# A change to a kernel

A Trainium2 kernel in Tile. Each change is traced through the code before it is run; then its result is given, and at the end why.

## The inputs

From the reference program:

~~~python
kernel_name = 'mk_metaformer_d2_conv_nchw128_0a6681'
~~~

The reference program's inputs, by name, type and shape:

~~~text
x: float32 [2, 128, 64, 64]
L0_conv_b1_offw: float32 [2, 128, 1, 1]
L0_conv_b1_offb: float32 [2]
L0_conv_b1_modw: float32 [1, 128, 1, 1]
L0_conv_b1_modb: float32 [1]
L0_conv_b1_regw: float32 [256, 128, 1, 1]
L0_conv_b1_gng: float32 [256]
L0_conv_b1_gnb: float32 [256]
L0_conv_b2_offw: float32 [2, 128, 1, 1]
L0_conv_b2_offb: float32 [2]
L0_conv_b2_modw: float32 [1, 128, 1, 1]
L0_conv_b2_modb: float32 [1]
L0_conv_b2_regw: float32 [256, 128, 1, 1]
L0_conv_b2_gng: float32 [256]
L0_conv_b2_gnb: float32 [256]
L0_conv_b3_offw: float32 [18, 128, 3, 3]
L0_conv_b3_offb: float32 [18]
L0_conv_b3_modw: float32 [9, 128, 3, 3]
L0_conv_b3_modb: float32 [9]
L0_conv_b3_regw: float32 [256, 128, 3, 3]
L0_conv_b3_gng: float32 [256]
L0_conv_b3_gnb: float32 [256]
L0_conv_b4_offw: float32 [98, 128, 7, 7]
L0_conv_b4_offb: float32 [98]
L0_conv_b4_modw: float32 [49, 128, 7, 7]
L0_conv_b4_modb: float32 [49]
L0_conv_b4_regw: float32 [256, 128, 7, 7]
L0_conv_b4_gng: float32 [256]
L0_conv_b4_gnb: float32 [256]
L0_conv_pool_w: float32 [256, 128, 1, 1]
L0_conv_pool_gng: float32 [256]
L0_conv_pool_gnb: float32 [256]
L0_conv_fuse_w: float32 [128, 1280, 1, 1]
L0_conv_fuse_gng: float32 [128]
L0_conv_fuse_gnb: float32 [128]
L0_ffn_router_w: float32 [128, 8]
L0_ffn_router_b: float32 [8]
L0_ffn_expert_w: float32 [8, 128, 128]
L0_ffn_expert_b: float32 [8, 128]
L1_conv_in_proj_w: float32 [512, 128]
L1_conv_dwconv_w: float32 [512, 1, 5, 5]
L1_conv_conv1d_w: float32 [256, 1, 4]
L1_conv_conv1d_b: float32 [256]
L1_conv_x_proj_w: float32 [40, 256]
L1_conv_dt_proj_w: float32 [256, 8]
L1_conv_dt_proj_b: float32 [256]
L1_conv_A_log: float32 [256, 16]
L1_conv_D: float32 [256]
L1_conv_out_proj_w: float32 [128, 256]
L1_conv_ca_fc1_w: float32 [16, 256]
L1_conv_ca_fc2_w: float32 [256, 16]
L1_conv_sa_conv_w: float32 [1, 2, 7]
L1_ffn_gate_w: float32 [64, 128]
L1_ffn_gate_b: float32 [64]
L1_ffn_weight1: float32 [64, 129, 512]
L1_ffn_weight2: float32 [64, 513, 128]
~~~

## The kernel

This version passes the check below. Parts that the changes do not touch are left out, as marked.

~~~python
import functools
from collections import deque
from contextlib import ExitStack
from itertools import chain
import concourse.bass as bass
import concourse.tile as tile
from concourse import mybir
from concourse._compat import with_exitstack
F32 = mybir.dt.float32
I32 = mybir.dt.int32
AF = mybir.ActivationFunctionType
ALU = mybir.AluOpType
AX = mybir.AxisListType
PSUM = bass.MemoryType.PSUM
ET = mybir.EngineType
DRAM = bass.MemoryType.DRAM
P = 128
B = 2
C = 128
H = W = 64
N = H * W
NT = N // P
GT = 4
OT = 2
# ... lines 25 to 27 left out
NG = NT // GT
BRANCH = [(1, 0), (1, 0), (3, 1), (7, 3)]
TAPS = [(j, ky, kx, p) for j, (k, p) in enumerate(BRANCH) for ky in range(k) for kx in range(k)]
NTAP = len(TAPS)
FIRST = [0, 1, 2, 11]
NO = 3 * NTAP
TW = H + 3
E0 = 8
E1 = 64
HID = 512
DS = 16
LC = 512
# ... lines 40 to 55 left out
class Env:
    def __init__(self, tc, ctx, d):
        self.tc, self.nc, self.d = tc, tc.nc, d
        cp = ctx.enter_context(tc.tile_pool(name="const", bufs=1))
        nc = self.nc
        self.ident = cp.tile([P, P], F32, name="ident")
        nc.sync.dma_start(out=self.ident, in_=d["c_ident"])
        self.gm16 = cp.tile([P, P], F32, name="gm16")
        nc.scalar.dma_start(out=self.gm16, in_=d["c_gm16"])
        self.gm8 = cp.tile([P, P], F32, name="gm8")
        nc.scalar.dma_start(out=self.gm8, in_=d["c_gm8"])
        self.zero = cp.tile([P, 512], F32, name="zero")
        nc.vector.memset(self.zero, 0.0)
# ... lines 69 to 74 left out
def token_norm_gen(env, pool, tag, src, dst, eps):
    nc = env.nc
    st = pool.tile([P, GT, 6], F32, name=tag + "_st", tag=tag + "_st")
    mv = pool.tile([P, GT, 2], F32, name=tag + "_mv", tag=tag + "_mv")
    rs = pool.tile([P, GT], F32, name=tag + "_rs", tag=tag + "_rs")
    for j in range(GT):
        nc.vector.bn_stats(st[:, j, :], src[:, j, :])
        nc.vector.bn_aggr(mv[:, j, :], st[:, j, :])
    yield from rstd_gen(nc, rs, mv[:, :, 1], eps)
    for j in range(GT):
        nc.vector.tensor_scalar(
            dst[:, j, :], src[:, j, :], mv[:, j, 0:1], rs[:, j : j + 1], ALU.subtract, ALU.mult
        )
    yield
def token_norm(*args):
    for _ in token_norm_gen(*args):
        pass
def transpose4(nc, ident, ps, srcs):
    for j, s in enumerate(srcs):
        nc.tensor.transpose(ps[:, j, :], s, ident)
def group_coefs_gen(env, pool, pp, mv, gamma, beta, gm, k, eps, tag):
    nc = env.nc
    new = lambda t: pool.tile([P, k], F32, name=f"{tag}_{t}", tag=f"{tag}_{t}")
    m, v, mg, d, sc, sh = (new(t) for t in ("m", "v", "mg", "d", "sc", "sh"))
# ... lines 99 to 101 left out
    for _ in range(4):
# ... lines 103 to 105 left out
    nc.vector.tensor_tensor(d, d, d, ALU.mult)
    nc.vector.tensor_tensor(d, d, mv[:, :, 1], ALU.add)
    nc.tensor.matmul(ps[:, 1, :], gm, d, start=True, stop=True)
    for _ in range(4):
# ... lines 110 to 113 left out
    nc.vector.tensor_tensor(sc, v, gamma, ALU.mult)
    nc.vector.tensor_tensor(d, mg, sc, ALU.mult)
    nc.vector.tensor_tensor(sh, beta, d, ALU.subtract)
    return sc, sh
class Side:
    def __init__(self):
        self.todo = deque()
    def add(self, *gens):
        self.todo.extend(gens)
    def step(self):
        while self.todo:
            try:
                return next(self.todo[0]) or SMALL
            except StopIteration:
                self.todo.popleft()
        return 0.0
    def drain(self):
        while self.todo:
            self.step()
def mixed(gens, n):
    todo, live = deque(gens), deque()
    while todo or live:
        if todo and len(live) < n:
            live.append(todo.popleft())
        gen = live.popleft()
        try:
            weight = next(gen)
            live.append(gen)
# ... lines 142 to 154 stand in the diff
        self.gn = wp.tile([P, 2, 10], F32, name="gn")
        self.gnf = wp.tile([P, 2], F32, name="gnf")
        self.stats = [wp.tile([P, 8, NG, 6], F32, name=f"stats{b}") for b in range(B)]
        self.xm = [wp.tile([P, 1], F32, name=f"xm{b}") for b in range(B)]
        self.table = [self.dp.tile([TW * TW, 4 * C], F32, name=f"table{b}", tag=f"table{b}") for b in range(B)]
        self.yd = [self.dp.tile([8, P, N], F32, name=f"yd{b}", tag=f"yd{b}") for b in range(B)]
        self.xp = [self.dp.tile([P, H + 6, W + 6], F32, name=f"xp{b}", tag=f"xp{b}") for b in range(B)]
        self.fd = [self.dp.tile([P, N], F32, name=f"fd{b}", tag=f"fd{b}") for b in range(B)]
        dram = lambda name, shape, dt: self.dp.tile(shape, dt, name=name, tag=name)
        self.w4d = {(1, g): dram(f"w4d{g}", [P, GT, NTAP, 4], F32) for g in range(NG)}
        self.idxd = {(1, g): dram(f"idxd{g}", [P, GT, NTAP], I32) for g in range(NG)}
        self.normed = set()
    def open_offsets(self, pool):
        wp = pool("l0a", 1)
        self.wa = wp.tile([P, 5, 10, 147], F32, name="wa")
        self.wb = wp.tile([P, 5, 5, 147], F32, name="wb")
        self.wc = wp.tile([P, 5, 5, NO], F32, name="wc")
        self.obias = wp.tile([P, NO], F32, name="obias")
        self.base = wp.tile([P, 4, NTAP], F32, name="base")
        self.xd = wp.tile([P, 3, XR, XC], F32, name="xd")
        self.yd0 = wp.tile([P, 3, 7, XC], F32, name="yd0")
        self.yd1 = wp.tile([P, 3, 6, XC], F32, name="yd1")
        self.padc = [wp.tile([P, 8, W + 6], F32, name=f"padc{i}") for i in range(2)]
        self.xsum = wp.tile([P, NG], F32, name="xsum")
        self.sp = pool("l0n", 1)
        self.op = pool("l0o", 1)
    def load_weights(self):
# ... lines 182 to 190 left out
        for r, at in ((0, 0), (2, 26)):
# ... lines 192 to 196 left out
        base, row = d["c_base"], OT * 2 * NTAP
        for il in range(4):
            own = self.base[il * 32 : (il + 1) * 32]
            at = base.offset + (il % 2) * 2 * NTAP
            load(own[:, 0:2, :], bass.AP(base.tensor, at, [[0, 32], [W * row, 2], [1, NTAP]]))
            at = base.offset + NTAP
            load(own[:, 2:4, :], bass.AP(base.tensor, at, [[2 * row, 32], [row, 2], [1, NTAP]]))
# ... lines 204 to 226 left out
        self.env.nc.sync.dma_start(out=self.regw[c], in_=self.env.d["regw"][:, c * CH : (c + 1) * CH, :])
    def zero_table(self, b):
        nc, z = self.env.nc, self.env.zero
        flat = self.table[b].rearrange("r e -> (r e)")
        n = TW * 4 * C // P
        for y in (0, TW - 2):
            to = flat[y * P * n : (y + 2) * P * n].rearrange("(t p n) -> p t n", t=2, p=P)
            nc.sync.dma_start(out=to, in_=z[:, :n].unsqueeze(1).to_broadcast([P, 2, n]))
        yield
        to = bass.AP(flat.tensor, flat.offset + (2 * TW - 2) * 4 * C, [[TW * 4 * C, H], [4 * C, 4], [1, 4 * C]])
        nc.sync.dma_start(out=to, in_=z[:H, :].unsqueeze(1).to_broadcast([H, 4, 4 * C]))
        yield
        for y in (0, 3 + H):
            nc.sync.dma_start(
                out=self.xp[b][:, y : y + 3, :], in_=z[:, : 3 * (W + 6)].rearrange("p (y x) -> p y x", y=3)
            )
    def norm(self, b, pp, tag):
        yield from self.zero_table(b)
        yield from mixed([self.norm_group(b, g, self.sp, pp, tag, slack=2) for g in range(NG)], 2)
        yield from self.norm_end(b)
    def norm_group(self, b, g, sp, pp, tag, xc=None, xn=None, slack=0):
        env, nc = self.env, self.env.nc
        tab = self.table[b].rearrange("(y x) e -> y x e", x=TW)
        xp = self.xp[b]
        if xc is None:
            xc = sp.tile([P, 512], F32, name=f"xc{g % 2}")
# ... lines 253 to 255 left out
        pt = pp.tile([P, GT, P], F32, name="nrm_pt", tag=tag)
        transpose4(nc, env.ident, pt, [xc[:, j * P : (j + 1) * P] for j in range(GT)])
        if xn is None:
            xn = sp.tile([P, GT, C], F32, name=f"xn{g % 2}")
        nc.scalar.copy(xn, pt)
        for _ in range(2 + slack):
            yield
        yield from token_norm_gen(env, sp, f"n0{g % 2}" if slack else "n0", xn, xn, 1e-6)
        pb = pp.tile([P, GT, P], F32, name="pad_pt", tag=tag)
        transpose4(nc, env.ident, pb, [xn[:, j, :] for j in range(GT)])
        at = self.padc[g % 2][:, :, 3 : 3 + W]
# ... lines 267 to 277 left out
        for _ in range(2 + slack):
# ... lines 279 to 281 left out
    def norm_end(self, b):
        nc = self.env.nc
        xm = self.xm[b]
# ... lines 285 to 288 left out
    def offset_stream(self, runs, ahead=None):
        nc = self.env.nc
        arith = iter(())
        todo = deque()
        def piece():
            nonlocal arith
            if todo:
                wait, fs = todo[0]
                if wait:
                    todo[0] = wait - 1, fs
# ... lines 299 to 307 left out
        for b, g, dst in runs:
# ... lines 309 to 322 left out
            run = {}
# ... lines 324 to 326 left out
            for fill in FILLS:
                self.p_f.rotate(-1)
                po = self.p_f[0].tile([P, 2, NO], F32, name="po")
# ... lines 330 to 345 left out
        for _ in arith:
# ... lines 347 to 350 left out
        self.env.nc.sync.dma_start(out=stage, in_=self.xp[b][:, y0 : y0 + XR, :])
# ... lines 352 to 378 left out
    def products(self, po, name, wins):
# ... lines 380 to 392 left out
        taps.sort(key=lambda t: -rank(*t[2:]))
        todo = []
# ... lines 395 to 408 left out
    def combine(self, fill, po, run, g, idx, w4, store):
        nc = self.env.nc
        two = lambda ap: ap.unsqueeze(1).to_broadcast([P, 2, NO])
        add = lambda out, x, y: nc.vector.tensor_tensor(out, x, y, ALU.add)
# ... lines 413 to 416 left out
        def new(other):
            run["raw"] = self.op.tile([P, OT, NO], F32, name="raw")
            add(run["raw"], run["to"], two(other))
        def first():
            run["to"] = self.op.tile([P, OT, NO], F32, name="to")
# ... lines 422 to 436 left out
    def corners(self, y0, py, raw, idx, w4, store):
        nc, sp = self.env.nc, self.op
        yxm = sp.tile([P, 3, OT, NTAP], F32, name="yxm")
        for i, (k, _) in enumerate(BRANCH):
# ... lines 441 to 475 left out
        row = sp.tile([P, n], F32, name="row")
# ... lines 477 to 500 left out
    def run(self, build, after):
        env, tc, nc = self.env, self.env.tc, self.env.nc
        pools = lambda ctx: lambda name, bufs, **kw: ctx.enter_context(tc.tile_pool(name=name, bufs=bufs, **kw))
        with ExitStack() as ctx:
# ... lines 505 to 510 left out
            first = ctx.enter_context(ExitStack())
# ... lines 512 to 518 left out
            with (
                tc.tile_pool(name="nrm", bufs=3) as sp,
                tc.tile_pool(name="nrmp", bufs=4, space=PSUM) as pp,
            ):
# ... lines 523 to 528 left out
                xn = self.vp.tile([P, GT, 4 * C], F32, name="v")
# ... lines 530 to 557 left out
            def more():
# ... lines 559 to 561 left out
            conv, rest = Side(), Side()
# ... lines 563 to 575 left out
            conv.drain()
# ... lines 577 to 579 left out
            side = ctx.enter_context(tc.tile_pool(name="l0ps", bufs=2, space=PSUM))
            rest.add(after(0, side))
            cur = self.load_group(1, 0)
            for g in range(NG):
                nxt = self.load_group(1, g + 1) if g + 1 < NG else None
                self.sample(1, g, *cur, conv, rest, 2, lambda: nxt)
# ... lines 586 to 600 left out
    def sample(self, b, g, idx, w4, conv, rest, pace, after):
        env, nc = self.env, self.env.nc
# ... lines 603 to 616 left out
        if not self.held:
            self.held.append(fetch(idx, 0))
        for br, (k, _) in enumerate(BRANCH):
            for t in range(FIRST[br], FIRST[br] + k * k):
# ... lines 621 to 624 left out
                if t + 1 < NTAP:
                    self.held.append(fetch(idx, t + 1))
                elif after():
                    self.held.append(fetch(after()[0], 0))
                v = self.held.popleft()
                v4 = v.rearrange("p j (q c) -> p j q c", q=4)
                w = pw[:, :, tw, :].unsqueeze(3).to_broadcast([P, GT, 4, C])
                nc.vector.tensor_tensor(v4, v4, w, ALU.mult)
# ... lines 633 to 635 left out
                pt = self.p_t.tile([P, GT, P], F32, name="pst")
                transpose4(nc, env.ident, pt, [v4[:, j, 0, :] for j in range(GT)])
                st = self.stp.tile([P, 512], F32, name="st", bufs=3)
                nc.scalar.copy(st, pt.rearrange("p j t -> p (j t)"))
                self.late.append(functools.partial(self.product, b, g, br, t, st))
                if len(self.late) > 2:
                    self.late.popleft()()
# ... lines 643 to 646 left out
                conv.step()
                for _ in range(pace):
                    rest.step()
    def product(self, b, g, br, t, st):
        nc = self.env.nc
        self.made[b] += 1
        first, last = t == FIRST[br], t == FIRST[br] + BRANCH[br][0] ** 2 - 1
        if first:
            self.out = [self.p_o.tile([P, 512], F32, name="out") for _ in range(2)]
        for half in range(2):
            nc.tensor.matmul(
# ... lines 658 to 660 left out
                start=first,
                stop=last,
            )
        c = t // CH
        if t % CH == CH - 1 and not (b == B - 1 and g == NG - 1 and c + 3 >= NCH):
            self.pending.append((4, functools.partial(self.load_chunk, (c + 3) % NCH)))
        if last:
            for half in range(2):
                r = 2 * br + half
                ys = self.stp.tile([P, 512], F32, name="ys", bufs=4)
# ... lines 671 to 679 stand in the diff
        nc.sync.dma_start(out=fw, in_=d["fuse_w"])
        nc.sync.dma_start(out=pw, in_=d["pool_w"])
        mv = fp.tile([P, 10, 2], F32, name="mv")
        while self.made[b] < NG * NTAP or self.pending:
            yield
        for i in range(8):
            nc.vector.bn_aggr(mv[:, i, :], stats[:, i, :, :])
            if i % 4 == 3:
# ... lines 688 to 690 left out
        for half in range(2):
            nc.tensor.matmul(px[:, half : half + 1], pw[:, half * P : (half + 1) * P], xm, start=True, stop=True)
        nc.vector.tensor_copy(mv[:, 8:10, 0], px)
        yield
        coefs = group_coefs_gen(env, fp, pp, mv, self.gn[:, 0, :], self.gn[:, 1, :], env.gm16, 10, 1e-5, "ga")
        sc, sh = yield from coefs
        x5 = fp.tile([P, 2], F32, name="x5")
        nc.vector.tensor_tensor(x5, mv[:, 8:10, 0], sc[:, 8:10], ALU.mult)
        nc.vector.tensor_tensor(x5, x5, sh[:, 8:10], ALU.add)
# ... lines 700 to 704 left out
        fv = fp.tile([P, 1], F32, name="fv")
        nc.vector.tensor_copy(fv, pf)
        yield
        nk = N // cs
        fst = fp.tile([P, nk, 6], F32, name="fst")
        def fetch(g):
            if g < nk:
                ycs[g] = sp.tile([P, 8, cs], F32, name="yc", bufs=2)
                cut = slice(g * cs, (g + 1) * cs)
                nc.sync.dma_start(out=ycs[g], in_=self.yd[b][:, :, cut].rearrange("r p t -> p r t"))
        ycs = {}
        fetch(0)
        for _ in range(3):
            yield
        held = deque()
        for g in range(nk):
            cut = slice(g * cs, (g + 1) * cs)
            yc = ycs.pop(g)
            fetch(g + 1)
            po = ps([P, cs], "pfo")
            for i in range(10):
                if i >= 2:
                    nc.tensor.matmul(po, fw[:, i - 2, :], yc[:, i - 2, :], start=i == 2, stop=i == 9)
                if i < 8:
                    nc.scalar.activation(
# ... lines 730 to 736 stand in the diff
            nc.scalar.activation(fa[:, :cs], po, AF.Identity, bias=fv)
            nc.scalar.dma_start(out=self.fd[b][:, cut], in_=fa[:, :cs])
            held.append(functools.partial(nc.vector.bn_stats, fst[:, g, :], fa[:, :cs]))
        for _ in range(2):
            for _ in range(4):
                yield
            held.popleft()()
        fmv = fp.tile([P, 1, 2], F32, name="fmv")
# ... lines 745 to 771 stand in the diff
        self.eb = wp.tile([E0, C], F32, name="eb")
        self.tri = wp.tile([P, E0, E0], F32, name="tri")
        nc.sync.dma_start(out=self.rw, in_=d["router_w"])
        nc.sync.dma_start(out=self.rb, in_=d["router_b"].partition_broadcast(P))
# ... lines 776 to 810 stand in the diff
        nc.scalar.activation(lg, lg, AF.Exp)
        yield
        yield
        nc.vector.tensor_reduce(s1, lg, AX.X, ALU.add)
        nc.vector.reciprocal(s1, s1)
        nc.vector.tensor_tensor(lg, lg, s1.unsqueeze(2).to_broadcast([P, GT, E0]), ALU.mult)
        mine = lg.unsqueeze(3).to_broadcast(big)
        other = lg.unsqueeze(2).to_broadcast(big)
# ... lines 819 to 823 left out
        nc.vector.tensor_tensor(eq, eq, self.tri.unsqueeze(1).to_broadcast(big), ALU.mult)
        nc.vector.tensor_tensor(gt, gt, eq, ALU.add)
        rank = sp.tile([P, GT, E0], F32, name="rank")
        nc.vector.tensor_reduce(rank, gt, AX.X, ALU.add)
        yield
        gate = sp.tile([P, GT, E0], F32, name="gate")
        nc.vector.scalar_tensor_tensor(gate, rank, 1.5, lg, ALU.is_lt, ALU.mult)
        nc.vector.tensor_reduce(s1, gate, AX.X, ALU.add)
# ... lines 832 to 872 stand in the diff
NPATCH = NI * NJ
NPOS = PH * PW
CG = 64
SMALL = 0.11
TB = 1
AHEAD = 3
BCB = 5
def view(ap, offset, dims):
    return bass.AP(ap.tensor, ap.offset + offset, [list(ap.ap[0])] + [list(x) for x in dims])
def position_matrices(env, pos):
    nc, w = env.nc, env.d["dwconv_w"]
    n = KP * NPOS * CG
    flat = pos.rearrange("o p s c -> o p (s c)")
    for o in range(512 // CG):
        for at in range(0, NPOS * CG, 512):
            nc.sync.dma_start(out=flat[o, :, at : at + 512], in_=env.zero[:KP, :512])
            if at % 1024:
                yield
    for t in range(25):
        dy, dx = divmod(t, 5)
        for o in range(512 // CG):
            to = bass.AP(
                pos.tensor,
                pos.offset + o * n + (dy * (PW + 4) + dx) * NPOS * CG,
                [[((PW + 4) * NPOS + PW) * CG, PH], [(NPOS + 1) * CG, PW], [1, CG]],
            )
            src = w[t : t + 1, o * CG : (o + 1) * CG].unsqueeze(1).to_broadcast([1, PW, CG])
            nc.sync.dma_start(out=to, in_=src.to_broadcast([PH, PW, CG]))
            yield
class L1Conv:
    def __init__(self, env, dp, wp, x2, x3):
# ... lines 904 to 910 stand in the diff
            t = wp.tile(shape, F32, name="w_" + name)
            nc.sync.dma_start(out=t, in_=d[name] if src is None else src)
            return t
        self.c1w = load("conv1d_w", [P, 2, 4])
        self.c1b = load("conv1d_b", [P, 2])
        self.xpw = load("x_proj_w", [P, 2, 40])
        self.dtb = load("dt_proj_b", [P, 2])
        self.A = load("A_log", [P, 2, DS])
# ... lines 919 to 923 left out
        self.sqb = wp.tile([P, len(SQUARES)], F32, name="sqb")
        for i, (_, t, _) in enumerate(SQUARES):
            nc.vector.memset(self.sqb[:, i : i + 1], t)
        nc.scalar.activation(self.A, self.A, AF.Exp)
        nc.vector.tensor_scalar(self.A, self.A, -1.0, None, ALU.mult)
        self.xsd = [self.dp.tile([256, 3 + N], F32, name=f"xsd{b}", tag=f"xsd{b}") for b in range(B)]
        self.zsd = [self.dp.tile([256, N], F32, name=f"zsd{b}", tag=f"zsd{b}") for b in range(B)]
        self.att = [self.dp.tile([2, N + 6], F32, name=f"att{b}", tag=f"att{b}") for b in range(B)]
        self.sad = [self.dp.tile([1, N], F32, name=f"sad{b}", tag=f"sad{b}") for b in range(B)]
        self.w1 = [wp.tile([P, 2, 4], F32, name=f"w1_{b}") for b in range(B)]
        for b in range(B):
            for h in range(2):
                nc.sync.dma_start(out=self.xsd[b][h * P : (h + 1) * P, 0:3], in_=self.env.zero[:, 0:3])
            for s in range(2):
# ... lines 938 to 943 stand in the diff
        held = deque()
        def later(*todo):
            held.append(todo)
            if len(held) > 2:
                for f in held.popleft():
                    f()
        def last():
            while held:
                for f in held.popleft():
                    f()
                yield 0.3
            yield
# ... lines 956 to 968 stand in the diff
            ch = o * CG % yg
            if ch == 0:
                Y = sp.tile([NPATCH, NPOS, yg], F32, name="Y", bufs=1)
            tm = sp.tile([KP, NPOS, CG], F32, name="tm", bufs=TB)
            nc.sync.dma_start(out=tm, in_=self.pos[o])
            X = sp.tile([KP, CG, NPATCH], F32, name="X", bufs=1)
            own = ipw[:, o * CG : (o + 1) * CG]
            for p0 in range(0, NPATCH, 8):
                ps = bank([KP, 8, CG], "ps1")
                for k in range(8):
                    i, j = divmod(p0 + k, NJ)
                    patch = hs[:, j, PH * i : PH * i + PH + 4, :].rearrange("p y x -> p (y x)")
                    nc.tensor.matmul(ps[:, k, :], patch, own, start=True, stop=True)
                later(copy(X[:, :, p0 : p0 + 8], ps.rearrange("p k c -> p c k")))
                yield 0.65
            yield from last()
            for c0 in range(0, CG, 8):
                ps = bank([NPATCH, 8, NPOS], "ps2")
# ... lines 987 to 990 left out
                later(copy(Y[:, :, ch + c0 : ch + c0 + 8], ps.rearrange("p c s -> p s c")))
                yield 0.45
            yield from last()
# ... lines 994 to 996 left out
            for py in range(PH):
                img = sp.tile([yg, NI, W], F32, name="img", tag="io", bufs=3)
                at = (o + 1) * CG % 256 or 256
                ch = slice(at - yg, at)
                dst = self.xsd[b][ch, 3:] if x_half else self.zsd[b][ch, :]
                dst = dst.rearrange("c (i y x) -> c y i x", y=PH, x=W)[:, py, :, :]
                for x0, nx in ((0, 4), (4, 2)):
                    ps = bank([yg, nx, NPATCH], "ps3")
                    for x in range(nx):
                        nc.tensor.transpose(ps[:, x, :], Y[:, py * PW + x0 + x, :], env.ident[:NPATCH, :NPATCH])
                    nj = NJ if x0 + nx <= W - PW * (NJ - 1) else NJ - 1
                    to = view(img, x0, [(W, NI), (PW, nj), (1, nx)])
                    todo = [copy(to, ps.rearrange("p x (i j) -> p i j x", j=NJ)[:, :, 0:nj, :])]
                    if x0:
                        todo.append(functools.partial(nc.sync.dma_start, out=dst, in_=img))
                    later(*todo)
                    if x0 or b == B - 1:
                        yield 0.45
            yield from last()
            if not x_half:
                nc.vector.tensor_reduce(zst[:, 0, (o - 4) * CG // yg, :], Y, AX.X, ALU.add)
                yield
# ... lines 1019 to 1034 stand in the diff
        nc.scalar.copy(
            hs[:, 1:NJ, rows, 0:PW].rearrange("p j y x -> p y j x"),
# ... lines 1037 to 1042 stand in the diff
        nc = self.env.nc
        xs = sp.tile([P, 512], F32, name="xst", tag="io", bufs=3)
        nc.sync.dma_start(out=xs, in_=self.xsd[b][half * P : (half + 1) * P, 3 + g * 512 : 3 + (g + 1) * 512])
        for _ in range(3):
            yield
        nc.vector.tensor_reduce(st[:, half, 0, g : g + 1], xs, AX.X, ALU.add)
        nc.vector.tensor_reduce(st[:, half, 1, g : g + 1], xs, AX.X, ALU.max)
        yield
    def channel_attention(self, b, sp, bank):
        nc = self.env.nc
        st = sp.tile([P, 2, 2, NG], F32, name="st8", bufs=1)
        yield from mixed([self.channel_stats(b, h, g, st, sp) for h in range(2) for g in range(NG)], 2)
        one = lambda shape, name: sp.tile(shape, F32, name=name, bufs=1)
        amp = one([P, 2, 2], "amp")
        for half in range(2):
            nc.vector.tensor_reduce(amp[:, half, 0:1], st[:, half, 0, :], AX.X, ALU.add)
            nc.vector.tensor_reduce(amp[:, half, 1:2], st[:, half, 1, :], AX.X, ALU.max)
            nc.vector.tensor_scalar(amp[:, half, 0:1], amp[:, half, 0:1], 1.0 / N, None, ALU.mult)
        yield
        p1 = bank([16, 2], "p1")
# ... lines 1063 to 1066 left out
        nc.vector.tensor_tensor(r2, r1, p1, ALU.mult)
        yield
        p2 = bank([P, 2, 2], "p2")
# ... lines 1070 to 1074 left out
        nc.vector.tensor_tensor(self.w1[b], self.c1w, ca.unsqueeze(2).to_broadcast([P, 2, 4]), ALU.mult)
        yield
    def position_attention(self, b, zst, sp, bank):
# ... lines 1078 to 1081 left out
        nc.vector.tensor_scalar(zz[:, 0, :], zz[:, 0, :], 1.0 / 256, None, ALU.mult)
        yield
        att = self.att[b]
        last = W - PW * (NJ - 1)
        for s in range(2):
            img = att[s, 3 : 3 + N].rearrange("(i y x) -> i y x", y=PH, x=W)
            for i in range(NI):
                src = zz[NJ * i : NJ * (i + 1), s, :].rearrange("p (y x) -> p y x", x=PW)
                nc.sync.dma_start(
                    out=img[i, :, 0 : W - last].rearrange("y (j x) -> j y x", x=PW), in_=src[0 : NJ - 1, :, :]
                )
                nc.sync.dma_start(out=img[i, :, W - last :].unsqueeze(0), in_=src[NJ - 1 : NJ, :, 0:last])
                if i % 2:
                    yield
        for _ in range(6):
            yield 0.25
        yield from mixed([self.position_weights(b, g, sp, bank) for g in range(NG)], 3)
    def position_weights(self, b, g, sp, bank):
        nc, att = self.env.nc, self.att[b]
        sh = sp.tile([14, 512], F32, name="sh14", tag="io", bufs=3)
        for s in range(2):
            nc.sync.dma_start(
                out=sh[7 * s : 7 * s + 7, :],
                in_=bass.AP(att.tensor, att.offset + s * (N + 6) + g * 512, [[1, 7], [1, 512]]),
# ... lines 1106 to 1108 left out
        pa = bank([1, 512], "pa")
        nc.tensor.matmul(pa, self.saw, sh, start=True, stop=True)
        row = sp.tile([1, 512], F32, name="row", tag="io", bufs=3)
        nc.scalar.activation(row, pa, AF.Sigmoid)
        nc.sync.dma_start(out=self.sad[b][:, g * 512 : (g + 1) * 512], in_=row)
        yield
    def prepare(self, b, k, sp, pp, res):
        env, nc = self.env, self.env.nc
        l0 = k * LC
        bank = lambda shape, name: pp.tile(shape, F32, name=name, tag="m")
        wk = lambda name: sp.tile([P, 2, LC], F32, name=name, tag="wk", bufs=5)
        xc = sp.tile([P, 2, LC + 3], F32, name="xc", bufs=1)
        nc.sync.dma_start(
            out=xc, in_=self.xsd[b].rearrange("(h p) l -> p h l", p=P)[:, :, l0 : l0 + LC + 3]
# ... lines 1123 to 1135 left out
        for h in halves:
            bias = self.c1b[:, h : h + 1]
# ... lines 1138 to 1183 left out
        nc.scalar.activation(e, e, AF.Exp, scale=-1.0)
# ... lines 1185 to 1189 left out
        for i, (sc, _, add) in enumerate(SQUARES):
# ... lines 1191 to 1206 left out
    def scan(self, sp, ps, pp, rest, ahead):
        env, nc = self.env, self.env.nc
# ... lines 1209 to 1214 left out
        NK = N // LC
# ... lines 1216 to 1218 left out
        gen, res = nxt(0)
        for _ in gen:
            pass
        units = [(k, n, half) for k in range(B * NK) for n in range(DS) for half in range(2)]
# ... lines 1223 to 1241 left out
        adds, py = deque(), {}
        def add(k, half, by, what, first, last):
            if first:
                py[k, half] = ps.tile([P, LC], F32, name=f"py{half}", tag=f"py{half}", bufs=1)
# ... lines 1246 to 1253 left out
        side, keep, credit = Side(), None, 0
        for u, (k, n, half) in enumerate(units):
# ... lines 1256 to 1258 left out
            last = n == DS - 2 and half == 0
# ... lines 1260 to 1277 left out
            sc = sp.tile([P, LC], F32, name="sc", bufs=6)
            nc.vector.tensor_tensor(sc, s, bc[:, 1, :], ALU.mult)
            keep = state[:, half, n : n + 1], s[:, LC - 1 : LC]
# ... lines 1281 to 1292 left out
        for _ in project(B * NK - 1):
            pass
    def project(self, b, k, py, ys, sp, pp):
        nc = self.env.nc
        xr = sp.tile([P, GT, C], F32, name="xr", bufs=1)
# ... lines 1298 to 1303 left out
        po = pp.tile([P, GT, P], F32, name="po", tag="m")
# ... lines 1305 to 1319 left out
    def run(self, after, ahead):
        tc = self.env.tc
        with (
            tc.tile_pool(name="scs", bufs=2) as sp,
            tc.tile_pool(name="scp", bufs=2, space=PSUM) as ps,
            tc.tile_pool(name="scm", bufs=3, space=PSUM) as pp,
# ... lines 1326 to 1335 left out
NHC = HID // P
EARLY = 9
LATE = 4
class L1Ffn:
    def __init__(self, env, ctx):
        self.env, self.ctx = env, ctx
        self.early, self.w1 = None, []
# ... lines 1343 to 1346 left out
        self.env.nc.sync.dma_start(out=w1, in_=src)
# ... lines 1348 to 1353 left out
    def run(self, x3, out):
        tc, nc, d = self.env.tc, self.env.nc, self.env.d
        env = self.env
        with ExitStack() as ctx:
            wp = ctx.enter_context(tc.tile_pool(name="f1w", bufs=1))
# ... lines 1359 to 1364 left out
            pq = ctx.enter_context(tc.tile_pool(name="f1q", bufs=1, space=PSUM))
            pd = pq.tile([P, P], F32, name="pd")
            self.gate(x3, G, s1, pd, late)
            hp = ctx.enter_context(tc.tile_pool(name="f1h", bufs=1))
# ... lines 1369 to 1378 left out
            with (
                tc.tile_pool(name="f1o", bufs=3) as sp,
                tc.tile_pool(name="f1op", bufs=4, space=PSUM) as pp,
            ):
                for i, (b, g) in enumerate(work):
# ... lines 1384 to 1386 left out
                    flat = px.rearrange("p j t -> p (j t)")
# ... lines 1388 to 1395 left out
    def gate(self, x3, G, s1, pd, late):
        env, tc, nc, d = self.env, self.env.tc, self.env.nc, self.env.d
        with (
            tc.tile_pool(name="f1r", bufs=1) as rp,
            tc.tile_pool(name="f1s", bufs=2) as sp,
            tc.tile_pool(name="f1p", bufs=2, space=PSUM) as pp,
        ):
            xn = rp.tile([P, NT, B, C], F32, name="xn")
            for g in range(NG):
                for b in range(B):
                    cut = slice(g * GT, (g + 1) * GT)
# ... lines 1407 to 1413 left out
            gb = rp.tile([P, 1], F32, name="gb")
# ... lines 1415 to 1420 left out
            for g in range(NG):
                pl = pp.tile([P, 512], F32, name="pl")
                for b in range(B):
                    dst = xn[:, g * GT : (g + 1) * GT, b, :]
                    token_norm(env, sp, "n3", dst, dst, 1e-5)
                    pb = pp.tile([P, GT, P], F32, name="pb")
                    transpose4(nc, env.ident, pb, [dst[:, j, :] for j in range(GT)])
                    xnt = sp.tile([P, 512], F32, name="xnt")
# ... lines 1429 to 1445 left out
            for g in range(NG):
                cut = slice(g * 512, (g + 1) * 512)
                nc.vector.tensor_tensor(G[:, cut], lg[:, cut], G[:, cut], ALU.subtract)
                nc.scalar.mul(G[:, cut], G[:, cut], total)
                pt = pp.tile([P, GT, P], F32, name="pgt", tag="pb")
# ... lines 1451 to 1463 left out
            for b in range(B):
                own = slice(b * E1, (b + 1) * E1)
                nc.vector.tensor_copy(rows[own, :], pw[own, b, :])
            nc.tensor.transpose(pd, rows, env.ident)
    def experts(self, hp, pd, ob, w2b, late, then):
        env, tc, nc, d = self.env, self.env.tc, self.env.nc, self.env.d
        K = E1 // EQ
        R = P // EQ
        own = hp.tile([P, E1, P], F32, name="own")
        for q in range(K):
            (nc.vector if q % 2 else nc.gpsimd).memset(own[:, q * EQ : (q + 1) * EQ, :], 0.0)
        w1b = hp.tile([P, K, HID], F32, name="w1b")
        for q in range(K):
            nc.scalar.dma_start(
                out=w1b[:, q, :],
                in_=d["weight1"][q * EQ : (q + 1) * EQ, C, :].unsqueeze(1).to_broadcast([EQ, R, HID]),
            )
        pick = hp.tile([P, K, NHC, P], F32, name="pick")
        nc.gpsimd.memset(pick, 0.0)
        for q in range(K):
            for c in range(NHC):
                to = view(pick, (q * NHC + c) * P + q * EQ, [(E1, B), (1, EQ)])
                nc.gpsimd.tensor_copy(to, view(env.ident, c * B, [(1, B), (R, EQ)]))
        for q in range(K):
            for b in range(B):
                to = view(own, q * EQ * P + b, [(P + R, EQ)])
                nc.vector.tensor_copy(to, pd[:, b * E1 + q * EQ : b * E1 + (q + 1) * EQ])
        with (
            tc.tile_pool(name="f1b", bufs=2) as bp,
            tc.tile_pool(name="f1hp", bufs=2, space=PSUM) as pp,
            tc.tile_pool(name="f1op1", bufs=1, space=PSUM) as po,
        ):
# ... lines 1496 to 1503 left out
            for q in range(K):
# ... lines 1505 to 1510 left out
                hs = bp.tile([P, HID], F32, name="hs")
                nc.vector.tensor_tensor(hs, ph, w1b[:, q, :], ALU.add)
                nc.scalar.activation(hs, hs, AF.Gelu)
                pt = pp.tile([P, NHC, P], F32, name="pt")
                for c in range(NHC):
                    nc.tensor.transpose(pt[:, c, :], view(hs, c, [(NHC, P)]), env.ident)
                to = view(own, q * EQ * P, [(P + R, EQ), (B, NHC), (1, B)])
                nc.vector.tensor_copy(to, view(pt, 0, [(R, EQ), (P, NHC), (1, B)]))
# ... lines 1519 to 1521 left out
            pa = po.tile([P, P], F32, name="pa")
            for q in range(K):
# ... lines 1524 to 1534 left out
                nc.scalar.copy(os, ph)
                for c in range(NHC):
                    nc.tensor.matmul(
                        pa, pick[:, q, c, :], os[:, c, :], start=q == 0 and c == 0, stop=q == K - 1 and c == NHC - 1
                    )
            for b in range(B):
                nc.vector.memset(ob[b], 0.0)
                mine = slice(b * E1, (b + 1) * E1)
                nc.vector.tensor_tensor(ob[b][mine, :], pa[mine, :], w2b[mine, :], ALU.add)
@with_exitstack
def metaformer_kernel(ctx: ExitStack, tc: tile.TileContext, d: dict, out: bass.AP):
# ... lines 1546 to 1552 stand in the diff
    with tc.manual_schedule(engines={ET.PE, ET.DVE, ET.Activation, ET.Pool, ET.SP}), ExitStack() as l0:
# ... lines 1554 to 1567 stand in the diff
def _layout(i):
    import numpy as np
    a = {k: np.asarray(v) for k, v in i.items()}
    d = {"x": a["x"].reshape(B, C, N)}
    wmat, bias = [], []
    for j, (k, _) in enumerate(BRANCH):
        ow, ob = a[f"L0_conv_b{j + 1}_offw"], a[f"L0_conv_b{j + 1}_offb"]
        w = np.concatenate([ow[0::2], ow[1::2], a[f"L0_conv_b{j + 1}_modw"]], 0)
        wmat.append(w.transpose(1, 2, 3, 0))
        bias += [ob[0::2], ob[1::2], a[f"L0_conv_b{j + 1}_modb"]]
# ... lines 1578 to 1581 left out
    d["obias"] = np.concatenate(bias)
# ... lines 1583 to 1595 left out
    d["expert_w"] = a["L0_ffn_expert_w"].transpose(1, 0, 2).reshape(C, E0 * C)
    d["expert_b"] = a["L0_ffn_expert_b"].reshape(1, E0 * C)
# ... lines 1598 to 1618 left out
        same = part[:, None] // n == part[None, :] // n
        d[f"c_gm{n}"] = same.astype(np.float32) / n
    base = np.empty((P, OT, 2, NTAP), np.float32)
    for t, (_, ky, kx, pad) in enumerate(TAPS):
        base[:, :, 0, t] = 2 * np.arange(OT)[None, :] + (part // W)[:, None] + ky - pad
        base[:, :, 1, t] = (part % W)[:, None] + kx - pad
    d["c_base"] = base.reshape(P, OT, 2 * NTAP)
    d["c_tri"] = np.tril(np.ones((E0, E0), np.float32), -1)
    return {k: np.ascontiguousarray(v) for k, v in d.items()}
def kernel(**inputs):
# ... lines 1629 to 1638 left out
    out = nc.dram_tensor("out_dram", (B, C, N), F32, kind="ExternalOutput").ap()
# ... lines 1640 to 1642 left out
    return r.results[0]["out_dram"].reshape(B, C, H, W)
~~~

## The check

Each version is built for the chip and then run in the instruction-level simulator with its race detector on. The run must end, and the outputs must be finite and agree with the reference within bounds. A version can fail by a data race, a semaphore race, a deadlock, NaN or inf, wrong values, a read of memory that it has not written, or a refusal by the build. The simulator fills memory that was never written with NaN and refuses most reads of bytes that still belong to an earlier tile. Tile gives a tile its slot at its first write; tiles of one tag take their slots in the order in which the code first writes them, while other ready work may be reordered; a deadlock over slots is found when the kernel is built.

## Change 1, to the kernel above

~~~diff
--- before.py
+++ after.py
@@ -142,13 +142,29 @@
             yield weight
         except StopIteration:
             pass
+def paced(gens, every, most, units):
+    todo, live, since = deque(gens), deque(), every
+    while todo or live:
+        if todo and (since >= every or not live) and len(live) < most:
+            live.append([todo.popleft(), 0])
+            since = 0
+        run = min(live, key=lambda r: r[1])
+        n = len(live)
+        try:
+            next(run[0])
+            run[1] += 1
+            if run is live[-1]:
+                since += 1
+            yield units / n
+        except StopIteration:
+            live.remove(run)
 def together(gens, n):
     for _ in mixed(gens, n):
         pass
 class L0Conv:
-    def __init__(self, env, ctx, x1):
+    def __init__(self, env, ctx):
         tc, nc, d = env.tc, env.nc, env.d
-        self.env, self.x1 = env, x1
+        self.env = env
         pool = lambda name, bufs, **kw: ctx.enter_context(tc.tile_pool(name=name, bufs=bufs, **kw))
         wp = pool("l0w", 1)
         self.dp = pool("l0d", 1, space=DRAM)
@@ -671,9 +687,9 @@
                 nc.scalar.copy(ys, self.out[half])
                 nc.scalar.dma_start(out=self.yd[b][r, :, g * 512 : (g + 1) * 512], in_=ys)
                 self.pending.append((4, functools.partial(nc.vector.bn_stats, self.stats[b][:, r, g, :], ys)))
-    def finish(self, b, fp, sp, pp, cs):
+    def finish(self, b, cp, fp, sp, pp, cs):
         env, nc, d = self.env, self.env.nc, self.env.d
-        x1, stats, xm = self.x1[b], self.stats[b], self.xm[b]
+        stats, xm = self.stats[b], self.xm[b]
         ps = lambda shape, name: pp.tile(shape, F32, name=name, tag="m")
         fw = fp.tile([P, 10, C], F32, name="fw")
         pw = fp.tile([P, 256], F32, name="pwl")
@@ -730,7 +746,7 @@
                         yc[:, i, :], yc[:, i, :], AF.Relu, bias=sh[:, i : i + 1], scale=sc[:, i : i + 1]
                     )
                 if i % 2:
-                    yield 0.38
+                    yield 0.75
                 if i == 7 and len(held) > 1:
                     held.popleft()()
             fa = sp.tile([P, 512], F32, name="fa", bufs=3)
@@ -745,27 +761,28 @@
         nc.vector.bn_aggr(fmv[:, 0, :], fst)
         coefs = group_coefs_gen(env, fp, pp, fmv, self.gnf[:, 0:1], self.gnf[:, 1:2], env.gm8, 1, 1e-5, "gf")
         sc, sh = yield from coefs
-        def residual(g):
-            cut = slice(g * 512, (g + 1) * 512)
-            xc = sp.tile([P, 512], F32, name="xr", bufs=2)
-            nc.sync.dma_start(out=xc, in_=d["x"][b, :, cut])
-            fa = sp.tile([P, 512], F32, name="fa", bufs=3)
-            nc.sync.dma_start(out=fa, in_=self.fd[b][:, cut])
-            for _ in range(3):
-                yield
-            nc.scalar.activation(fa, fa, AF.Relu, bias=sh, scale=sc)
-            yield
-            yield
-            for py in range(2):
-                nat = view(xc, py * W, [(2 * W, 4), (2, 32), (1, 2)])
-                nc.vector.tensor_tensor(nat, view(fa, py * 256, [(32, 4), (1, 32), (P, 2)]), nat, ALU.add)
-            nc.sync.dma_start(out=x1[:, cut], in_=xc)
-            yield
-        yield from mixed([residual(g) for g in range(NG)], 2)
+        keep = cp.tile([P, 2], F32, name="keep")
+        nc.vector.tensor_copy(keep[:, 0:1], sc)
+        nc.vector.tensor_copy(keep[:, 1:2], sh)
+        return keep
+    def residual(self, b, g, keep, xc, sp):
+        nc, cut = self.env.nc, slice(g * 512, (g + 1) * 512)
+        nc.sync.dma_start(out=xc, in_=self.env.d["x"][b, :, cut])
+        fa = sp.tile([P, 512], F32, name="fa", tag="t", bufs=4)
+        nc.sync.dma_start(out=fa, in_=self.fd[b][:, cut])
+        for _ in range(3):
+            yield
+        nc.scalar.activation(fa, fa, AF.Relu, bias=keep[:, 1:2], scale=keep[:, 0:1])
+        yield
+        yield
+        for py in range(2):
+            nat = view(xc, py * W, [(2 * W, 4), (2, 32), (1, 2)])
+            nc.vector.tensor_tensor(nat, view(fa, py * 256, [(32, 4), (1, 32), (P, 2)]), nat, ALU.add)
+        yield
 class L0Ffn:
     def __init__(self, env, dp, wp, gp):
         nc, d = env.nc, env.d
-        self.env, self.dp, self.gp = env, dp, gp
+        self.env, self.dp, self.gp, self.used = env, dp, gp, 0
         self.rw = wp.tile([P, E0], F32, name="rw")
         self.rb = wp.tile([P, E0], F32, name="rb")
         self.ew = wp.tile([P, E0 * C], F32, name="ew")
@@ -776,35 +793,44 @@
         nc.sync.dma_start(out=self.ew, in_=d["expert_w"])
         nc.sync.dma_start(out=self.eb, in_=d["expert_b"].rearrange("o (e c) -> (o e) c", c=C))
         nc.sync.dma_start(out=self.tri, in_=d["c_tri"].partition_broadcast(P))
-    def group(self, b, g, x1, x2, sp, pp):
+    def take(self):
+        while self.used > 1:
+            yield
+        self.used += 1
+    def give(self):
+        self.used -= 1
+    def group(self, b, g, residual, norm, x2, sp, pp):
         env, nc = self.env, self.env.nc
         bank = lambda shape, name: pp.tile(shape, F32, name=name, tag="m")
-        more = 2 if b == B - 1 else 0
-        xt = sp.tile([P, GT, C], F32, name="xt")
-        xc = sp.tile([P, GT, P], F32, name="xc")
-        nc.sync.dma_start(out=xc.rearrange("p j t -> p (j t)"), in_=x1[:, g * 512 : (g + 1) * 512])
-        yield
-        yield
+        row = lambda name: sp.tile([P, GT, C], F32, name=name, tag="t", bufs=4)
+        xc = sp.tile([P, 512], F32, name="xc", bufs=4)
+        yield from residual(b, g, xc, sp)
+        yield from self.take()
         pt = bank([P, GT, P], "pt")
-        transpose4(nc, env.ident, pt, [xc[:, j, :] for j in range(GT)])
+        transpose4(nc, env.ident, pt, [xc[:, j * P : (j + 1) * P] for j in range(GT)])
+        yield
+        xt = row("xt")
         nc.scalar.copy(xt, pt)
-        for _ in range(2 + more):
-            yield
-        xn = sp.tile([P, GT, C], F32, name="xn")
-        yield from token_norm_gen(env, sp, "n1", xt, xn, 1e-5)
+        self.give()
+        yield
+        yield from token_norm_gen(env, sp, "n1", xt, xt, 1e-5)
+        yield from self.take()
         pb = bank([P, GT, P], "pb")
-        transpose4(nc, env.ident, pb, [xn[:, j, :] for j in range(GT)])
+        transpose4(nc, env.ident, pb, [xt[:, j, :] for j in range(GT)])
+        yield
         xnt = sp.tile([P, GT, P], F32, name="xnt")
         nc.scalar.copy(xnt, pb)
-        yield
+        self.give()
+        yield
+        yield from self.take()
         pl = bank([P, GT, E0], "pl")
         for j in range(GT):
             nc.tensor.matmul(pl[:, j, :], xnt[:, j, :], self.rw, start=True, stop=True)
-        for _ in range(2 + more):
-            yield
+        yield
         big = [P, GT, E0, E0]
         lg = sp.tile([P, GT, E0], F32, name="lg")
         nc.vector.tensor_tensor(lg, pl, self.rb.unsqueeze(1).to_broadcast([P, GT, E0]), ALU.add)
+        self.give()
         s1 = sp.tile([P, GT], F32, name="s1")
         nc.vector.tensor_reduce(s1, lg, AX.X, ALU.max)
         nc.vector.tensor_tensor(lg, lg, s1.unsqueeze(2).to_broadcast([P, GT, E0]), ALU.subtract)
@@ -832,41 +858,56 @@
         nc.vector.reciprocal(s1, s1)
         nc.vector.tensor_tensor(gate, gate, s1.unsqueeze(2).to_broadcast([P, GT, E0]), ALU.mult)
         yield
+        yield from self.take()
         pg = bank([E0, GT, P], "pg")
         for j in range(GT):
             nc.tensor.transpose(pg[:, j, :], gate[:, j, :], env.ident)
-        gtr = sp.tile([E0, GT, P], F32, name="gtr")
-        nc.scalar.copy(gtr, pg)
+        yield
+        gtr = sp.tile([E0, 512], F32, name="gtr")
+        nc.scalar.copy(gtr, pg.rearrange("e j t -> e (j t)"))
+        self.give()
         gd = self.dp.tile([E0, 512], F32, name=f"gd{b}_{g}", tag=f"gd{b}_{g}")
-        nc.scalar.dma_start(out=gd, in_=gtr.rearrange("e j t -> e (j t)"))
+        nc.scalar.dma_start(out=gd, in_=gtr)
+        for _ in range(2):
+            yield
         gb = sp.tile([P, E0, 512], F32, name="gb")
         nc.sync.dma_start(out=gb, in_=gd.partition_broadcast(P))
-        for _ in range(3 + 4 * more):
-            yield 0.2
-        flat = xnt.rearrange("p j t -> p (j t)").unsqueeze(1)
+        for _ in range(3):
+            yield
+        flat = xnt.rearrange("p j t -> p (j t)")
         h = E0 - self.gp
-        if self.gp:
-            nc.gpsimd.tensor_tensor(gb[:, h:, :], gb[:, h:, :], flat.to_broadcast([P, E0 - h, 512]), ALU.mult)
         for e in range(0, h, 2):
-            nc.vector.tensor_tensor(
-                gb[:, e : e + 2, :], gb[:, e : e + 2, :], flat.to_broadcast([P, 2, 512]), ALU.mult
-            )
-            yield
-        po = bank([P, GT, C], "po")
-        for j in range(GT):
-            cut = slice(j * P, (j + 1) * P)
-            for e in range(E0):
-                nc.tensor.matmul(
-                    po[:, j, :], gb[:, e, cut], self.ew[:, e * C : (e + 1) * C], start=e == 0, stop=False
-                )
-            nc.tensor.matmul(po[:, j, :], gtr[:, j, :], self.eb, start=False, stop=True)
-            if j % 2:
+            if self.gp:
+                for i in range(e, e + 2):
+                    nc.gpsimd.tensor_tensor(gb[:, h + i, :], gb[:, h + i, :], flat, ALU.mult)
+                    nc.vector.tensor_tensor(gb[:, i, :], gb[:, i, :], flat, ALU.mult)
+                    yield
+            else:
+                two = flat.unsqueeze(1).to_broadcast([P, 2, 512])
+                nc.vector.tensor_tensor(gb[:, e : e + 2, :], gb[:, e : e + 2, :], two, ALU.mult)
                 yield
-        for _ in range(1 + 2 * more):
-            yield
-        nc.vector.tensor_tensor(xt, xt, po, ALU.add)
-        nc.sync.dma_start(out=x2[:, g * GT : (g + 1) * GT, :], in_=xt)
-        yield
+        yield from self.take()
+        po = bank([P, 512], "po")
+        for e in range(E0):
+            nc.tensor.matmul(po, self.ew[:, e * C : (e + 1) * C], gb[:, e, :], start=e == 0, stop=False)
+            if e == E0 // 2:
+                yield
+        nc.tensor.matmul(po, self.eb, gtr, start=False, stop=True)
+        yield
+        yield
+        nc.vector.tensor_tensor(xc, xc, po, ALU.add)
+        self.give()
+        yield
+        yield from self.take()
+        pq = bank([P, GT, P], "pq")
+        transpose4(nc, env.ident, pq, [xc[:, j * P : (j + 1) * P] for j in range(GT)])
+        yield
+        xo = row("xo")
+        nc.scalar.copy(xo, pq)
+        self.give()
+        nc.sync.dma_start(out=x2[:, g * GT : (g + 1) * GT, :], in_=xo)
+        yield
+        yield from norm(b, xo, row("hn"), g, sp, bank, self)
 PH, PW = 8, 6
 KP = (PH + 4) * (PW + 4)
 NI, NJ = H // PH, (W + PW - 1) // PW
@@ -904,7 +945,7 @@
         nc, d = env.nc, env.d
         self.env, self.dp, self.x2, self.x3 = env, dp, x2, x3
         self.pos = dp.tile([512 // CG, KP, NPOS, CG], F32, name="pos")
-        self.wp = wp
+        self.wp, self.hs = wp, {}
     def constants(self):
         nc, d, wp = self.env.nc, self.env.d, self.wp
         def load(name, shape, src=None):
@@ -938,6 +979,13 @@
                 nc.sync.dma_start(out=self.att[b][s : s + 1, 0:3], in_=self.env.zero[0:1, 0:3])
                 nc.sync.dma_start(out=self.att[b][s : s + 1, N + 3 :], in_=self.env.zero[0:1, 0:3])
             yield
+    def borders(self, b, hp):
+        hs = self.hs[b] = hp.tile([P, NJ, H + 4, PW + 4], F32, name="hs")
+        for j in range(NJ):
+            self.env.nc.vector.memset(hs[:, j, :, :], 0.0)
+            if j % 4 == 3:
+                yield
+        yield
     def convs(self, b, sp, pp):
         env, nc, d = self.env, self.env.nc, self.env.d
         bank = lambda shape, name: pp.tile(shape, F32, name=name, tag="m")
@@ -956,13 +1004,8 @@
         copy = lambda out, in_: functools.partial(nc.scalar.copy, out, in_)
         ipw = sp.tile([P, 512], F32, name="ipw", bufs=1)
         nc.sync.dma_start(out=ipw, in_=d["in_proj_w"])
-        hs = sp.tile([P, NJ, H + 4, PW + 4], F32, name="hs", bufs=1)
-        for j in range(NJ):
-            nc.vector.memset(hs[:, j, :, :], 0.0)
-            if j % 4 == 3:
-                yield
-        yield
-        yield from mixed([self.norm(b, g, hs, sp, bank) for g in range(NG)], 2)
+        hs = self.hs[b]
+        yield
         yg = CG if b == 0 else 2 * CG
         zst = sp.tile([NPATCH, 2, 256 // yg, NPOS], F32, name="zst", bufs=1)
         for o in range(512 // CG):
@@ -1019,16 +1062,12 @@
                 nc.vector.tensor_reduce(zst[:, 1, (o - 4) * CG // yg, :], Y, AX.X, ALU.max)
             yield
         yield from mixed([self.position_attention(b, zst, sp, bank), self.channel_attention(b, sp, bank)], 2)
-    def norm(self, b, g, hs, sp, bank):
-        env, nc = self.env, self.env.nc
-        hn = sp.tile([P, GT, C], F32, name="hn", tag="io", bufs=3)
-        nc.sync.dma_start(out=hn, in_=self.x2[b][:, g * GT : (g + 1) * GT, :])
-        yield
-        yield
-        yield from token_norm_gen(env, sp, "n2", hn, hn, 1e-6)
+    def norm(self, b, x, hn, g, sp, bank, banks):
+        env, nc, hs = self.env, self.env.nc, self.hs[b]
+        yield from token_norm_gen(env, sp, "n2", x, hn, 1e-6)
+        yield from banks.take()
         pb = bank([P, GT, P], "pb")
         transpose4(nc, env.ident, pb, [hn[:, j, :] for j in range(GT)])
-        yield
         yield
         pb = pb.rearrange("p j (y x) -> p (j y) x", x=W)
         rows = slice(2 + 8 * g, 10 + 8 * g)
@@ -1037,6 +1076,7 @@
             pb[:, :, 4:W].rearrange("p y (j x) -> p y j x", x=PW),
         )
         nc.scalar.copy(hs[:, 0, rows, 2:PW], pb[:, :, 0:4])
+        banks.give()
         nc.scalar.copy(hs[:, 0 : NJ - 1, rows, PW : PW + 4], hs[:, 1:NJ, rows, 0:4])
         yield
     def channel_stats(self, b, half, g, st, sp):
@@ -1546,7 +1586,6 @@
     env = Env(tc, ctx, d)
     dp = ctx.enter_context(tc.tile_pool(name="x", bufs=1, space=DRAM))
     tile_d = lambda shape, name: [dp.tile(shape, F32, name=f"{name}{b}", tag=f"{name}{b}") for b in range(B)]
-    x1 = tile_d([P, N], "x1_")
     x2, x3 = tile_d([P, NT, C], "x2_"), tile_d([P, NT, C], "x3_")
     keep = ctx.enter_context(tc.tile_pool(name="keep", bufs=1))
     last = L1Ffn(env, ctx)
@@ -1554,14 +1593,18 @@
         mixer = L1Conv(env, dp, keep, x2, x3)
         def after(b, pp):
             first = b == 0
-            with tc.tile_pool(name=f"fin{b}", bufs=1) as sp:
-                yield from conv.finish(b, sp, sp, pp, 256)
-            with tc.tile_pool(name=f"f0w{b}", bufs=1) as wp, tc.tile_pool(name=f"f0s{b}", bufs=2) as sp:
-                ffn = L0Ffn(env, dp, wp, 0 if first else E0 // 2)
-                yield from mixed([ffn.group(b, g, x1[b], x2[b], sp, pp) for g in range(NG)], 2)
-            with tc.tile_pool(name=f"cv{b}", bufs=2) as sp:
-                yield from mixer.convs(b, sp, pp)
-        conv = L0Conv(env, l0, x1)
+            with tc.tile_pool(name=f"hp{b}", bufs=1) as hp:
+                with tc.tile_pool(name=f"fin{b}", bufs=1) as sp:
+                    keep = yield from conv.finish(b, hp, sp, sp, pp, 512)
+                yield from mixer.borders(b, hp)
+                residual = lambda b, g, xc, sp: conv.residual(b, g, keep, xc, sp)
+                with tc.tile_pool(name=f"f0w{b}", bufs=1) as wp, tc.tile_pool(name=f"f0s{b}", bufs=2) as sp:
+                    ffn = L0Ffn(env, dp, wp, 0 if first else E0 // 2)
+                    groups = [ffn.group(b, g, residual, mixer.norm, x2[b], sp, pp) for g in range(NG)]
+                    yield from paced(groups, 12, 4, 0.5)
+                with tc.tile_pool(name=f"cv{b}", bufs=2) as sp:
+                    yield from mixer.convs(b, sp, pp)
+        conv = L0Conv(env, l0)
         conv.run(chain(mixer.constants(), position_matrices(env, mixer.pos)), after)
         mixer.run(functools.partial(after, 1), last.ahead)
     last.run(x3, out)
~~~

### Trace

1. The hunks in order.
   - New `paced(gens, every, most, units)`, and `L0Conv` loses `x1`.
   - `finish` takes `cp`, chunk 512, and returns `keep` [128,2].
   - `residual` becomes a method writing `xc` and `fa` (tag "t", bufs 4).
   - `L0Ffn` gains `take`/`give` (`used`, limit 2). `group` is rewritten: "t" holds `fa`, `xt`, `xo`, `hn`; `xc` has bufs 4; `xnt`, `lg`, `gtr`, `gb` keep the pool default.
   - The expert matmul is turned: `po` [128,512], then `pq` transposes.
   - `borders` puts `hs` in `hp`; `convs` uses `self.hs[b]`; `norm` works from `xo`.
   - `x1` goes from DRAM. `after` calls `paced(groups, 12, 4, 0.5)` with pool `f0s{b}` at `bufs=2`.

2. `keep`: written by two `tensor_copy` from `sc`, `sh`, in pool `hp`, which encloses the later pools. It is read as `bias=keep[:, 1:2], scale=keep[:, 0:1]`, the same roles as before. The local `keep` inside `after` does not shadow the outer pool in `metaformer_kernel`. The values arrive before any residual runs, since `yield from conv.finish` returns first.

3. Expert product. Before: out[token, c] from lhsT `gb` and rhs `ew`. Now `matmul(po, ew[:, e], gb[:, e, :])` gives [c, token], with K=128 and N=512 fp32, exactly one bank. The bias is lhsT `eb` [8,128] and rhs `gtr` [8,512]. One start at e=0 and one stop at the bias, so one accumulation group. `xc` is channel by token, so `xc + po` matches and `pq` turns it to token rows. Layout agrees.

4. Pool engine: `nc.gpsimd.tensor_tensor(gb[:, h + i, :], ..., flat)` touches SBUF only; with `gp`=4, h=4, e=0,2 and i=e,e+1 cover 0..3 and 4..7. All eight experts are scaled once. For `gp`=0, pairs 0,2,4,6 cover eight.

5. PSUM count: every `bank` in `group` and `norm` is preceded by `take`, which yields `while self.used > 1`. At most two are claimed in program order. The pool `l0ps` is opened with `bufs=2` for b=0, so the tag "m" limit matches at trace time.

6. Does `paced` stagger the groups by 12 steps? `run = min(live, key=lambda r: r[1])` picks the run with the fewest steps. First trips: r0 is appended with count 0 and takes 12 steps; `since` is 12, so r1 is appended. The minimum is now r1 (0 against 12), so r1 takes 12 steps while r0 stands still. Then r2 takes 12, then r3. With four live, `len(live) < most` stops further starts. All four counts are 12; ties go to the first, so from then on each round steps r0, r1, r2, r3 once. The stagger disappears: the groups march at equal counts.

7. Which tiles does each hold meanwhile? `xnt = sp.tile([P, GT, P], F32, name="xnt")` has no `bufs`, so two slots in `f0s`. It lives from the copy out of `pb` to the last product with `flat`. `gb` has two slots too.

8. Step numbers for one group (k = yields in `rstd_gen`, whose lines are left out): 7 takes `pt`; 8 writes `xt`; 9 starts the stats; 9+k applies the norm; 10+k takes `pb`; 11+k writes `xnt`; 12+k takes `pl`; 13+k writes `lg` and gives. After `lg`, the printed lines show four yields before `pg` (two after `Exp`, one after `rank`, one after `gate`), so `pg` comes no sooner than 17+k. Products come only after `gtr`, `gd`, five more yields and the `gb` load.

9. Run it with k=2. At count 12, r0 and r1 each hold `pb`, so `used` is 2; r2 and r3 spend counts 7 to 12 yielding in `take`. Round 13: r0 and r1 write `xnt0`, `xnt1` and give; r2 and r3 take `pt`. Round 14: r0 and r1 wait for banks; r2 and r3 write `xt` and give. Round 15: r0 and r1 take `pl`. Round 16: `lg`, give. Round 18: r2 and r3 take `pb2`, `pb3`. Round 19: `xnt2`, `xnt3` are written. `pg0` comes no sooner than round 20.

10. Does another k escape? With k=1, every group writes its `xnt` at step 12, so `xnt2` is traced before r0 even reaches `pl0`. With k of 3 or more all four are still before `pb` at count 12, so they take it within a few rounds of each other, ahead of `pg0`. With k=0, r2 reaches `pb` in round 16 and `pg0` is no sooner than 17. In each case `pb2` and `pb3` precede `pg0`.

11. Could Tile reorder its way out? `xnt2` is the third tile of a two-slot tag, so it needs `xnt0` released: r0's products, hence `gb0`, `gd0`, `gtr0`, `pg0`. `pg0` is a tag "m" tile, first written after `pb2` and `pb3`, with two slots. `pb2` is released only when `nc.scalar.copy(xnt, pb)` for r2 runs, and `pb3` only after `xnt3`, which waits on `xnt1` and so on `pg1`. Thus `pg0` waits on `pb2`/`pb3`, these on `xnt2`/`xnt3`, these on `pg0`/`pg1`. The cycle follows from the tags' write order alone. The `take` counter does not break it: `give` is a trace-time decrement, not a wait on the copy.

12. Is "t" a further trouble? In lockstep four `xo` could be live when `hn` needs a fifth slot. That comes later than step 11 in the program.

13. Space: `hs` is 11*68*10*4 = 29,920 bytes per partition, moved from `cv` to `hp`, and `yc` at 512 is 2*16 KiB. The surrounding pools are partly left out, so no total can be formed.

14. Ranking: the slot cycle among `xnt` and tag "m" is certain on every schedule and is met at the build. Space refusal cannot be shown, and layouts, `keep` and Pool operands hold. The forecast is a deadlock over slots, found when the kernel is built.

Verdict before the run: it deadlocks (chance of passing: 5 in 100).

### Result

The version deadlocked.

~~~text
DeadlockException: Deadlock detected!
Tile regw2_20594 (needed by I-20595, InstDMACopy from kernel.py::243) is waiting for a slot of tag 'regw2' (without tag= or offset=, a tile's tag is its name) of pool 'l0rw' (bufs=1); all of that tag's slots are held by regw2_20094.
Tile xnt_20340 (needed by I-20341, InstTensorCopy from kernel.py::822) is waiting for a slot of tag 'xnt' (without tag= or offset=, a tile's tag is its name) of pool 'f0s0' (bufs=2); all of that tag's slots are held by xnt_19899, xnt_19928.
Tile v_20569 (needed by I-20572, InstDMACopy from kernel.py::611) is waiting for a slot of tag 'v' (without tag= or offset=, a tile's tag is its name) of pool 'l0v' (bufs=6); all of that tag's slots are held by v_20374, v_20411, v_20443, v_20474, v_20510, v_20540.
If the tiles on a line above must be live at the same time, raise bufs= for their tag or give some of them another tag.
  line 1683, in kernel: with _tile.TileContext(nc) as tc:
~~~

## Trying a fix

Steps 6 and 9 to 11 found it: `xnt_20340` is the third `xnt` in `f0s0` (bufs=2), behind `xnt_19899` and `xnt_19928`. The `regw2` and `v` lines likely follow from blocked queues. New runs need the live minimum as starting count, keeping the 12-step stagger.

~~~diff
--- before.py
+++ after.py
@@ -147,5 +147,5 @@
     while todo or live:
         if todo and (since >= every or not live) and len(live) < most:
-            live.append([todo.popleft(), 0])
+            live.append([todo.popleft(), min((r[1] for r in live), default=0)])
             since = 0
         run = min(live, key=lambda r: r[1])
~~~

With k=2, `xnt` lives from step 13 to 29, about 16 steps; the third comes 24 steps after the first, so two slots suffice. `gb` and `gtr` live for at most about 10 steps. At most four "t" tiles coincide, and a group ends near step 40, before a fifth starts at 48. Waits in `take` eat some margin. Left-out yields, SBUF space and a later fault hidden by this one remain risks. Chance of passing: 80 in 100.

The patched version passed the check.

The run confirms that starting a newcomer at the live minimum removes the slot cycle and the waits that the message listed; the patched version was not run on a chip. The patch cures the fault and gives up nothing of the change: up to four groups are still live and they start 12 steps apart, though by the step counts above the first ends near step 40, soon after the fourth starts at 36. The forecast's step numbers take k=2 and rest on the left-out lines of `rstd_gen`. The pass does not prove them, nor any other hunk alone.

## Why change 1 failed

To be safe in any order, a tag of which each generator holds one tile at a time needs as many slots as generators can reach its first write before the first holder's last access is traced. With fewer slots the build deadlocks where, as here, that last access cannot be moved ahead of the write that waits. That a slot is freed only after every access to its tile is Tile's release rule. Before the change, `mixed(..., 2)` kept at most two groups live, so two `xnt` slots sufficed in any order. `paced` with `most` of 4 relies on the stagger instead, and a newcomer counted from 0 destroys it.

On a chip. The build stops while the instructions are being ordered, so no program exists and nothing reaches a chip.

The trace in hindsight. One point in step 2 is false, without effect on the forecast: the local `keep` in `after`, which is nested in `metaformer_kernel`, does shadow the outer pool's name there. This is harmless, since `after` never uses that pool and the outer name is not rebound. Step 6 decided the case, by running `min` and seeing the stagger vanish; steps 7 to 11 carried it to `xnt`. Step 8 rests on the left-out lines of `rstd_gen`, but step 10 covers the other values of k. Step 11 closes the cycle through tag "m", which the message does not list. If `tc.manual_schedule`, whose working is not printed, keeps the Activation queue in the order of the code, that order closes it as well: the copy into `gtr` stands behind the third copy into `xnt`. The trace leaves this out. The doubts about "t" in step 12 and space in step 13 are settled for the patched version, which keeps those pools and passes; "t" under lockstep was not reached.

To carry over. When a change alters which of several interleaved generators steps next, run the new rule by hand until all are live, and compare how many reach a tag's first write before the first holder's last read with that tag's `bufs`.
